# Slot counts and tag layout of the pair pipeline's SBUF tiles (adj, adjb, r/bt/nt, ant, x1), with the adjacency transpose moved to another place in the step

A Trainium2 kernel in Tile, reviewed for correctness before it was run.

## The reference

~~~python
import numpy as np
import jax
import jax.numpy as jnp
def _softmax(x, axis=-1):
    return jax.nn.softmax(x, axis=axis)
def _gelu(x):
    return jax.nn.gelu(x, approximate=True)
def _silu(x):
    return jax.nn.silu(x)
def _sigmoid(x):
    return jax.nn.sigmoid(x)
def _layernorm(x, axis=-1, eps=1e-5):
    m = jnp.mean(x, axis=axis, keepdims=True)
    v = jnp.var(x, axis=axis, keepdims=True)
    return (x - m) / jnp.sqrt(v + eps)
def _scatter_add(tgt, idx, src, axis=0):
    return tgt.at[idx].add(src)
def _segment_sum(src, seg, n):
    return jax.ops.segment_sum(src, seg, n)
kernel_name = 'mk_adj_preln_d2_adj_512_5e125e'
def setup_inputs(seed: int = 0):
    np.random.seed(seed)
    _w = jnp.asarray
    def _rec_inputs():
        import jax
        import jax.numpy as jnp
        _gk = jax.random.key(seed)
        x = 7.22e-05 + 1 * jax.random.normal(jax.random.fold_in(_gk, 1), (128, 128, 512), jnp.float32)
        _w = (1.0 + jnp.arange(128, dtype=jnp.float32)) ** -0.5
        _w = _w / _w.mean()
        _pij = jnp.clip(0.125 * _w[:, None] * _w[None, :], 0.0, 1.0)
        _a = jax.random.uniform(jax.random.fold_in(_gk, 2), (128, 128, 128)) < _pij
        _a = jnp.logical_or(_a, jnp.swapaxes(_a, -1, -2))
        _a = jnp.logical_or(_a, jnp.eye(128, dtype=bool))
        _af = _a.astype(jnp.float32)
        _af = _af * jax.random.uniform(jax.random.fold_in(_gk, 3), (128, 128, 128), jnp.float32, 0.05, 1)
        adj = _af
        return x, adj
    x, adj = _rec_inputs()
    def _L0_gnn_setup():
        import jax, jax.numpy as jnp
        import numpy as np
        EPS_LN = 1e-05
        def hypergraph_conv(x, adj, W, b):
            N, C, _ = adj.shape
            H = (adj != 0).astype(x.dtype)
            w = adj.reshape(N, -1)[:, :C]
            xw = jnp.einsum('ncd,hd->nch', x, W)
            Dn = jnp.einsum('nce,ne->nc', H, w)
            Dn = jnp.where(Dn > 0, 1.0 / Dn, 0.0)
            Be = H.sum(axis=1)
            Be = jnp.where(Be > 0, 1.0 / Be, 0.0)
            m = Be[:, :, None] * jnp.einsum('nce,nch->neh', H, xw)
            out = Dn[:, :, None] * jnp.einsum('nce,neh->nch', H, m)
            return out + b
        def layer_norm(x, g, b):
            mu = jnp.mean(x, axis=-1, keepdims=True)
            var = jnp.var(x, axis=-1, keepdims=True)
            return (x - mu) * jax.lax.rsqrt(var + EPS_LN) * g + b
        key = jax.random.key(seed)
        ks = jax.random.split(key, 4)
        N, C, Din, Dh, Dout = (16, 1024, 512, 1024, 512)
        x = jax.random.normal(ks[0], (N, C, Din), dtype=jnp.float32)
        adj = jax.random.uniform(ks[1], (N, C, C), dtype=jnp.float32, minval=0.1, maxval=1.0)
        W1 = jax.random.normal(ks[2], (Dh, Din), dtype=jnp.float32) * (1.0 / np.sqrt(Din))
        b1 = jnp.zeros((Dh,), dtype=jnp.float32)
        gamma = jnp.ones((Dh,), dtype=jnp.float32)
        beta = jnp.zeros((Dh,), dtype=jnp.float32)
        W2 = jax.random.normal(ks[3], (Dout, Dh), dtype=jnp.float32) * (1.0 / np.sqrt(Dh))
        b2 = jnp.zeros((Dout,), dtype=jnp.float32)
        return {'x': x, 'adj': adj, 'W1': W1, 'b1': b1, 'gamma': gamma, 'beta': beta, 'W2': W2, 'b2': b2}
    _L0_gnn_all = _L0_gnn_setup()
    _L0_gnn_in = {k: v for k, v in _L0_gnn_all.items() if k in ('W1', 'b1', 'gamma', 'beta', 'W2', 'b2', )}
    del _L0_gnn_all
    def _L1_gnn_setup():
        import jax, jax.numpy as jnp
        import numpy as np
        EPS = 1e-06
        key = jax.random.key(seed)
        k1, k2, k3 = jax.random.split(key, 3)
        B, N, F, O = (8, 4096, 512, 512)
        x = jax.random.normal(k1, (B, N, F), dtype=jnp.float32)
        adj = jax.random.uniform(k2, (B, N, N), dtype=jnp.float32)
        W = jax.random.normal(k3, (O, 2 * F), dtype=jnp.float32) * (1.0 / np.sqrt(2 * F))
        return {'x': x, 'adj': adj, 'W': W}
    _L1_gnn_all = _L1_gnn_setup()
    _L1_gnn_in = {k: v for k, v in _L1_gnn_all.items() if k in ('W', )}
    del _L1_gnn_all
    return {
        "x": x,
        "adj": adj,
        "L0_gnn_W1": _L0_gnn_in["W1"],
        "L0_gnn_b1": _L0_gnn_in["b1"],
        "L0_gnn_gamma": _L0_gnn_in["gamma"],
        "L0_gnn_beta": _L0_gnn_in["beta"],
        "L0_gnn_W2": _L0_gnn_in["W2"],
        "L0_gnn_b2": _L0_gnn_in["b2"],
        "L1_gnn_W": _L1_gnn_in["W"],
    }
def reference(x, adj, L0_gnn_W1, L0_gnn_b1, L0_gnn_gamma, L0_gnn_beta, L0_gnn_W2, L0_gnn_b2, L1_gnn_W):
    import jax
    import jax.numpy as jnp
    def _L0_gnn_ref(x, adj, W1, b1, gamma, beta, W2, b2):
        import jax, jax.numpy as jnp
        import numpy as np
        EPS_LN = 1e-05
        def hypergraph_conv(x, adj, W, b):
            N, C, _ = adj.shape
            H = (adj != 0).astype(x.dtype)
            w = adj.reshape(N, -1)[:, :C]
            xw = jnp.einsum('ncd,hd->nch', x, W)
            Dn = jnp.einsum('nce,ne->nc', H, w)
            Dn = jnp.where(Dn > 0, 1.0 / Dn, 0.0)
            Be = H.sum(axis=1)
            Be = jnp.where(Be > 0, 1.0 / Be, 0.0)
            m = Be[:, :, None] * jnp.einsum('nce,nch->neh', H, xw)
            out = Dn[:, :, None] * jnp.einsum('nce,neh->nch', H, m)
            return out + b
        def layer_norm(x, g, b):
            mu = jnp.mean(x, axis=-1, keepdims=True)
            var = jnp.var(x, axis=-1, keepdims=True)
            return (x - mu) * jax.lax.rsqrt(var + EPS_LN) * g + b
        h = jax.nn.relu(hypergraph_conv(x, adj, W1, b1))
        h = layer_norm(h, gamma, beta)
        y = hypergraph_conv(h, adj, W2, b2)
        return y + x
    def _L1_gnn_ref(x, adj, W):
        import jax, jax.numpy as jnp
        import numpy as np
        EPS = 1e-06
        deg = jnp.sum(adj, axis=-1, keepdims=True)
        agg = jnp.einsum('bij,bjf->bif', adj, x) / jnp.maximum(deg, EPS)
        cat = jnp.concatenate([x, agg], axis=2)
        out = jnp.einsum('bnf,of->bno', cat, W)
        return jax.nn.relu(out)
    h = jnp.maximum(_layernorm(x, axis=-1), 0.0)
    x = x + _L0_gnn_ref(h, adj, L0_gnn_W1, L0_gnn_b1, L0_gnn_gamma, L0_gnn_beta, L0_gnn_W2, L0_gnn_b2)
    h = jnp.maximum(_layernorm(x, axis=-1), 0.0)
    x = x + _L1_gnn_ref(h, adj, L1_gnn_W)
    return x
~~~

## The kernel before

This version deadlocked:

~~~text
DeadlockException: Deadlock detected!
Tile adj_t_108 (needed by I-111, InstDMACopy from kernel.py::60) is waiting for a slot of tag 'adj' of pool 'pool' (bufs=1); all of that tag's slots are held by adj_t_99.
If the tiles on a line above must be live at the same time, raise bufs= for their tag or give some of them another tag.
  line 504, in kernel: with tile.TileContext(nc) as tc:
~~~

~~~python
from contextlib import ExitStack
import concourse.bass as bass
import concourse.tile as tile
from concourse import mybir
from concourse._compat import with_exitstack
FP = mybir.dt.float32
AF = mybir.ActivationFunctionType
ALU = mybir.AluOpType
AX = mybir.AxisListType
PSUM = bass.MemoryType.PSUM
DRAM = bass.MemoryType.DRAM
EPS_LN = 1e-5
EPS_DEG = 1e-6
TINY = 1.1754943508222875e-38
@with_exitstack
def gnn_kernel(
    ctx: ExitStack,
    tc: tile.TileContext,
    x: bass.AP,
    adj: bass.AP,
    w1t: bass.AP,
    b1: bass.AP,
    gamma: bass.AP,
    beta: bass.AP,
    w2t: bass.AP,
    b2: bass.AP,
    wt: bass.AP,
    out: bass.AP,
):
    nc = tc.nc
    N, C, D = x.shape
    DH = w1t.shape[1]
    P = 128
    B = 32
    Q = P // B
    KD, KH = D // P, DH // P
    NP = N // 2
    assert C == P and D == 512 and DH == 2 * D and N % 2 == 0
    ADD, SUB, MUL, MAX = ALU.add, ALU.subtract, ALU.mult, ALU.max
    const = ctx.enter_context(tc.tile_pool(name="const", bufs=1))
    pool = ctx.enter_context(tc.tile_pool(name="pool", bufs=2))
    dram = ctx.enter_context(tc.tile_pool(name="dram", bufs=3, space=DRAM))
    psum = ctx.enter_context(tc.tile_pool(name="psum", bufs=6, space=PSUM))
    def bank(name):
        return psum.tile([P, 512], FP, tag="w", name=name)
    def small_bank(name):
        return psum.tile([P, 512], FP, tag="n", name=name, bufs=2)
    X, ADJ, ADJB = {}, {}, {}
    def load_blocks(dst, src):
        for j in range(Q):
            nc.sync.dma_start(
                out=dst[B * j : B * (j + 1)].rearrange("b g (i a) -> b g i a", a=B),
                in_=src.rearrange("g (i b) (j a) -> j b g i a", b=B, a=B)[j],
            )
    def load(p):
        pair = slice(2 * p, 2 * p + 2)
        ADJ[p] = pool.tile([P, 2, P], FP, tag="adj", name="adj_t", bufs=1)
        ADJB[p] = pool.tile([P, 2, P], FP, tag="adjb", name="adjb", bufs=1)
        X[p] = pool.tile([P, 2, D], FP, tag="x", name="x_t", bufs=4)
        nc.sync.dma_start(out=ADJ[p], in_=adj[pair].rearrange("g c e -> c g e"))
        load_blocks(ADJB[p], adj[pair])
        nc.sync.dma_start(out=X[p], in_=x[pair].rearrange("g c d -> c g d"))
    b1_bc = const.tile([P, DH], FP, name="b1_bc")
    b2_bc = const.tile([P, D], FP, name="b2_bc")
    gb = const.tile([P, 2, KH], FP, name="gb")
    eps = const.tile([P, 1], FP, name="eps")
    nc.vector.memset(eps, EPS_LN)
    def operands(tag, k, n):
        return {m: const.tile([P, k, n], FP, name=tag + m)
                for m in ("b11", "b21", "b22", "t1", "t2", "t3", "t4")}
    w1, w2, w3 = operands("w1", 2, 512), operands("w2", 4, 256), operands("w3", 2, 512)
    BLOCKS = (("b11", 0, 0), ("t3", 0, 1), ("b22", 1, 1), ("b21", 1, 0))
    def load_w1():
        for m, rows, cols in BLOCKS:
            nc.scalar.dma_start(
                out=w1[m],
                in_=w1t[256 * rows : 256 * rows + 256, 512 * cols : 512 * cols + 512]
                .rearrange("(k p) h -> p k h", p=P))
    def load_small():
        nc.sync.dma_start(out=b1_bc, in_=b1.partition_broadcast(P))
        for jj in range(Q):
            for i, v in enumerate((gamma, beta)):
                src = v.rearrange("(l a) (j h) -> j a h l", a=B, j=Q)[jj]
                for h in range(2):
                    nc.sync.dma_start(out=gb[B * jj : B * (jj + 1), i, 4 * h : 4 * h + 4],
                                      in_=src[:, h, :])
        nc.sync.dma_start(out=b2_bc, in_=b2.partition_broadcast(P))
    def load_w2():
        for jj in range(Q):
            src = w2t.rearrange("(j k a) o -> j a k o", j=Q, a=B)[jj]
            for m, rows, cols in BLOCKS:
                nc.gpsimd.dma_start(
                    out=w2[m][B * jj : B * (jj + 1)],
                    in_=src[:, 4 * rows : 4 * rows + 4, 256 * cols : 256 * cols + 256])
    def load_w3():
        for jj in range(Q):
            src = wt.rearrange("(n j k a) o -> j a n k o", n=2, j=Q, a=B)[jj]
            for m, rows, cols in BLOCKS:
                nc.gpsimd.dma_start(out=w3[m][B * jj : B * (jj + 1)],
                                    in_=src[:, cols, 2 * rows : 2 * rows + 2, :])
    def weight_sums(w, eng):
        eng.tensor_tensor(w["t1"], w["t3"], w["b11"], SUB)
        nc.gpsimd.tensor_tensor(w["t3"], w["b22"], w["t3"], SUB)
        eng.tensor_tensor(w["t2"], w["b22"], w["t1"], SUB)
        eng.tensor_tensor(w["t4"], w["b21"], w["t2"], SUB)
    c0 = const.tile([P, D], FP, name="c0")
    def prepare_w2():
        pc = small_bank("pc")
        for k in range(KH):
            betas = pool.tile([P, P], FP, tag="betas", name="betas")
            nc.vector.tensor_copy(betas, gb[:, 1, k : k + 1].to_broadcast([P, P]))
            for cols, ms in enumerate((("b11", "b21"), ("t3", "b22"))):
                nc.tensor.matmul(pc[:, 256 * cols : 256 * cols + 256], betas,
                                 w2[ms[k // 4]][:, k % 4, :], start=(k == 0 and cols == 0),
                                 stop=(k == KH - 1), skip_group_check=True)
        nc.vector.tensor_copy(c0, pc)
        for m, rows in (("t3", 0), ("b11", 0), ("b22", 1), ("b21", 1)):
            for k in range(4):
                nc.scalar.activation(w2[m][:, k, :], w2[m][:, k, :], AF.Copy,
                                     scale=gb[:, 0, 4 * rows + k : 4 * rows + k + 1])
        weight_sums(w2, nc.vector)
    def ln_stats(src, mv, tag):
        width = src.shape[-1]
        st = pool.tile([P, width // 512, 6], FP, tag=tag + "st", name="st")
        for i in range(width // 512):
            nc.vector.bn_stats(st[:, i, :], src[:, i * 512 : (i + 1) * 512])
        nc.vector.bn_aggr(mv, st.rearrange("p i s -> p (i s)"))
    def ln_scale(mv, tag):
        sd = pool.tile([P, 2], FP, tag=tag + "sd", name="sd")
        nc.scalar.activation(sd, mv[:, :, 1], AF.Sqrt, bias=eps)
        rs = pool.tile([P, 2, 2], FP, tag=tag + "rs", name="rs")
        nc.vector.reciprocal(rs[:, 0, :], sd)
        nc.vector.scalar_tensor_tensor(rs[:, 1, :], mv[:, :, 0], -1.0, rs[:, 0, :], MUL, MUL)
        return rs
    def seven(w, left, kk, n, hooks, fill):
        A, Bb, Cc = bank("pA"), bank("pB"), bank("pC")
        A, Bb, Cc = A[:, :n], Bb[:, :n], Cc[:, :n]
        def product(dst, lhs, rhs, first):
            for k in range(kk):
                nc.tensor.matmul(dst, left[lhs](k), w[rhs][:, k, :], start=(first and k == 0),
                                 stop=(k == kk - 1), skip_group_check=True)
        for name, dst, lhs, rhs, first in (
            ("p1", A, "a11", "b11", True),
            ("p2", Bb, "a12", "b21", True),
            ("p6", A, "s2", "t2", False),
            ("p5", Cc, "s1", "t1", True),
            ("p7", A, "s3", "t3", False),
            ("fill", None, None, None, None),
            ("p4", A, "a22", "t4", False),
            ("p3", Cc, "s4", "b22", False),
        ):
            if dst is None:
                for f in fill:
                    f()
            else:
                product(dst, lhs, rhs, first)
            if hooks["bg"]:
                for f in hooks["bg"].pop(0):
                    f()
            if name in hooks:
                hooks[name](A, Bb, Cc)
    MV, RS = {}, {}
    HT, ANT, SB, S, DN = ({} for _ in range(5))
    H0, L1, R, NT, L2, G, X1, H3, H3T, L3, GB, OP, PZ, PS = ({} for _ in range(14))
    def stats(p, kind, g):
        if (kind, p) not in MV:
            MV[kind, p] = pool.tile([P, 2, 2], FP, tag=f"mv{kind}", name="mv")
        src = R[p][g] if kind == 2 else (X if kind == 1 else X1)[p][:, g, :]
        ln_stats(src, MV[kind, p][:, g, :], f"l{kind}")
    def scales(p, kind):
        RS[kind, p] = ln_scale(MV.pop((kind, p)), f"l{kind}")
    def prep_adj(p):
        a = ADJ.pop(p)
        deg = pool.tile([P, 2], FP, tag="deg", name="deg")
        nc.vector.tensor_reduce(deg, a, AX.X, ADD)
        nc.vector.tensor_scalar(deg, deg, EPS_DEG, None, MAX)
        nc.vector.reciprocal(deg, deg)
        nc.vector.tensor_tensor(a, a, deg.unsqueeze(2).to_broadcast([P, 2, P]), MUL)
        d = dram.tile([2, P, P], FP, tag="and", name="an_scratch")
        nc.sync.dma_start(out=d.rearrange("g c e -> c g e"), in_=a)
        anb = pool.tile([P, 2, P], FP, tag="anb", name="anb", bufs=1)
        load_blocks(anb, d)
        ANT[p] = anb
    def prep_incidence(p, part):
        if part == 0:
            at = pool.tile([P, 2, P], FP, tag="ht", name="adjt", bufs=1)
            nc.vector.transpose(at.rearrange("p g c -> p (g c)"),
                                ADJB.pop(p).rearrange("p g c -> p (g c)"))
            SB[p] = pool.tile([P, 2, P + 1], FP, tag="sb", name="sb", bufs=1)
            nc.vector.tensor_copy(SB[p][:, :, P : P + 1], at[:, :, 0:1])
            nc.vector.tensor_scalar(at, at, 0.0, None, ALU.not_equal)
            HT[p] = at
            return
        cnt = pool.tile([P, 2], FP, tag="cnt", name="cnt")
        nc.vector.tensor_reduce(cnt, HT[p], AX.X, ADD)
        nc.vector.tensor_scalar(cnt, cnt, 1.0, None, MAX)
        nc.vector.reciprocal(cnt, cnt)
        nc.vector.tensor_tensor(SB[p][:, :, :P], HT[p], cnt.unsqueeze(2).to_broadcast([P, 2, P]), MUL)
    def prep_norm(p, g):
        rs = RS[1, p]
        if g == 0:
            H0[p] = pool.tile([P, 2, D], FP, tag="h0", name="h0", bufs=1)
        nc.scalar.activation(H0[p][:, g, :], X[p][:, g, :], AF.Relu,
                             bias=rs[:, 1, g : g + 1], scale=rs[:, 0, g : g + 1])
    def residual(p, g):
        nc.gpsimd.tensor_tensor(X[p][:, g, :], X[p][:, g, :], H0[p][:, g, :], ADD)
        nc.gpsimd.tensor_tensor(X[p][:, g, :], X[p][:, g, :], b2_bc, ADD)
    def prep_ant(p):
        anb = ANT[p]
        ANT[p] = pool.tile([P, 2, P], FP, tag="ant", name="ant", bufs=5)
        nc.vector.transpose(ANT[p].rearrange("p g c -> p (g c)"), anb.rearrange("p g c -> p (g c)"))
    def node_matrix(p):
        ps = small_bank("ps_s")
        sb, ht = SB.pop(p), HT.pop(p)
        for g in range(2):
            nc.tensor.matmul(ps[:, g * 256 : g * 256 + P + 1], ht[:, g, :], sb[:, g, :],
                             start=True, stop=True)
        v = ps.rearrange("p (g c) -> p g c", g=2)
        S[p] = pool.tile([P, 2, P], FP, tag="s", name="s", bufs=3)
        nc.scalar.activation(S[p], v[:, :, :P], AF.Copy)
        inv = pool.tile([P, 2], FP, tag="inv", name="inv")
        nc.vector.tensor_scalar(inv, v[:, :, P], TINY, None, MAX)
        nc.vector.reciprocal(inv, inv)
        DN[p] = pool.tile([P, 2], FP, tag="dinv", name="dinv", bufs=4)
        nc.vector.scalar_tensor_tensor(DN[p], v[:, :, P], 0.0, inv, ALU.is_gt, MUL)
    def left_tiles(tag, names, k):
        return {m: pool.tile([P, k, P], FP, tag=tag + m, name=tag + m, bufs=1) for m in names}
    def chunked(tiles):
        return {m: (lambda k, t=t: t[:, k, :]) for m, t in tiles.items()}
    def conv1_nodes(p):
        h = H0[p]
        pz = []
        for g in range(2):
            z = small_bank("pz")
            for k in range(KD):
                nc.tensor.matmul(z[:, k * P : (k + 1) * P], h[:, g, k * P : (k + 1) * P],
                                 S[p][:, g, :], start=True, stop=True)
            pz.append(z.rearrange("p (k c) -> p k c", k=KD))
        PZ[p] = pz
    def conv1_left(p):
        pz = PZ.pop(p)
        l = left_tiles("z", ("a11", "a12", "a22", "s1", "s2", "s3", "s4"), 2)
        nc.scalar.activation(l["a11"], pz[0][:, :2], AF.Copy)
        nc.scalar.activation(l["a22"], pz[1][:, 2:], AF.Copy)
        nc.scalar.activation(l["a12"], pz[0][:, 2:], AF.Copy)
        nc.vector.tensor_tensor(l["s1"], pz[1][:, :2], l["a22"], ADD)
        nc.vector.tensor_tensor(l["s3"], l["a11"], pz[1][:, :2], SUB)
        nc.gpsimd.tensor_tensor(l["s2"], l["s1"], l["a11"], SUB)
        nc.gpsimd.tensor_tensor(l["s4"], l["a12"], l["s2"], SUB)
        L1[p] = chunked(l)
    def conv1_weights(p, bg, fill):
        dn = DN[p]
        ra, rb = (pool.tile([P, DH], FP, tag="r", name="r", bufs=4) for _ in range(2))
        R[p] = [ra, rb]
        lo, hi = slice(0, 512), slice(512, 1024)
        da, db = dn[:, 0:1], dn[:, 1:2]
        stt = nc.vector.scalar_tensor_tensor
        def p7(A, Bb, Cc):
            nc.scalar.activation(rb[:, hi], A, AF.Copy, scale=db)
            stt(rb[:, hi], Cc, db, rb[:, hi], MUL, ADD)
            nc.gpsimd.tensor_tensor(rb[:, hi], rb[:, hi], b1_bc[:, hi], ADD)
        def p3(A, Bb, Cc):
            stt(ra[:, hi], Cc, da, ra[:, hi], MUL, ADD)
            for h in (lo, hi):
                nc.gpsimd.tensor_tensor(ra[:, h], ra[:, h], b1_bc[:, h], ADD)
        seven(w1, L1.pop(p), 2, 512, {
            "bg": bg,
            "p1": lambda A, Bb, Cc: nc.scalar.activation(ra[:, lo], A, AF.Copy, scale=da),
            "p2": lambda A, Bb, Cc: stt(ra[:, lo], Bb, da, ra[:, lo], MUL, ADD),
            "p6": lambda A, Bb, Cc: nc.scalar.activation(ra[:, hi], A, AF.Copy, scale=da),
            "p7": p7,
            "p4": lambda A, Bb, Cc: stt(rb[:, lo], A, db, b1_bc[:, lo], MUL, ADD),
            "p3": p3,
        }, fill)
    def inner_relu(p, g):
        nc.scalar.activation(R[p][g], R[p][g], AF.Relu)
    def inner_norm(p, g):
        rs = RS[2, p]
        nc.scalar.activation(R[p][g], R[p][g], AF.Identity, bias=rs[:, 1, g : g + 1],
                             scale=rs[:, 0, g : g + 1])
    def inner_transpose(p, g):
        t = pool.tile([P, Q, B, KH], FP, tag="r", name="bt", bufs=4)
        nc.vector.transpose(t.rearrange("p j b k -> p j k b"),
                            R[p][g].rearrange("p (j k b) -> p j k b", j=Q, k=KH))
        d = dram.tile([P, DH], FP, tag="nd", name="n_scratch")
        nc.sync.dma_start(out=d, in_=t.rearrange("p j b k -> p (j b k)"))
        nt = pool.tile([P, P, KH], FP, tag="r", name="nt", bufs=4)
        for jj in range(Q):
            nc.sync.dma_start(
                out=nt[B * jj : B * (jj + 1)].rearrange("a (i b) k -> a i (b k)", b=B),
                in_=d.rearrange("(i a) (j e) -> j a i e", a=B, j=Q)[jj])
        NT[p, g] = nt
    def conv2_left(p, *names):
        if p not in L2:
            L2[p] = {m: pool.tile([P, 4, P], FP, tag="n" + m, name="n" + m, bufs=1)
                     for m in ("a11", "a12", "a22", "s1", "s2", "s3", "s4")}
        l = L2[p]
        na, nb = (NT[p, g].rearrange("p c k -> p k c") if (p, g) in NT else None for g in range(2))
        tt, copy = nc.vector.tensor_tensor, nc.scalar.activation
        for m in names:
            if m == "a11":
                copy(l[m], na[:, :4], AF.Copy)
            elif m == "a12":
                copy(l[m], na[:, 4:], AF.Copy)
            elif m == "a22":
                copy(l[m], nb[:, 4:], AF.Copy)
            elif m == "s1":
                tt(l[m], nb[:, :4], nb[:, 4:], ADD)
            elif m == "s2":
                tt(l[m], l["s1"], l["a11"], SUB)
            elif m == "s3":
                tt(l[m], na[:, :4], nb[:, :4], SUB)
            elif m == "s4":
                nc.gpsimd.tensor_tensor(l[m], l["a12"], l["s2"], SUB)
    def conv2_weights(p, bg, fill):
        G[p] = g = pool.tile([P, 2, D], FP, tag="g", name="g", bufs=1)
        lo, hi = slice(0, 256), slice(256, 512)
        tt, copy = nc.vector.tensor_tensor, nc.scalar.activation
        def p7(A, Bb, Cc):
            copy(g[:, 1, hi], A, AF.Copy)
            tt(g[:, 1, hi], Cc, g[:, 1, hi], ADD)
            nc.gpsimd.tensor_tensor(g[:, 1, hi], g[:, 1, hi], c0[:, hi], ADD)
        def p3(A, Bb, Cc):
            tt(g[:, 0, hi], Cc, g[:, 0, hi], ADD)
            nc.gpsimd.tensor_tensor(g[:, 0, :], g[:, 0, :], c0, ADD)
        seven(w2, chunked(L2.pop(p)), 4, 256, {
            "bg": bg,
            "p1": lambda A, Bb, Cc: copy(g[:, 0, lo], A, AF.Copy),
            "p2": lambda A, Bb, Cc: tt(g[:, 0, lo], Bb, g[:, 0, lo], ADD),
            "p6": lambda A, Bb, Cc: copy(g[:, 0, hi], A, AF.Copy),
            "p7": p7,
            "p4": lambda A, Bb, Cc: tt(g[:, 1, lo], A, c0[:, lo], ADD),
            "p3": p3,
        }, fill)
    def conv2_nodes(p):
        g, s = G.pop(p), S.pop(p)
        for i in (1, 0):
            py = small_bank("py")
            nc.tensor.matmul(py, s[:, i, :], g[:, i, :], start=True, stop=True)
            PS[p, i] = py
    def conv2_out(p, g):
        if p not in X1:
            X1[p] = pool.tile([P, 2, D], FP, tag="x1", name="x1", bufs=3)
        nc.vector.scalar_tensor_tensor(X1[p][:, g, :], PS.pop((p, g)), DN[p][:, g : g + 1],
                                       X[p][:, g, :], MUL, ADD)
    def layer1_norm(p, g):
        rs = RS[3, p]
        if p not in H3:
            H3[p] = pool.tile([P, 2, D], FP, tag="h3", name="h3", bufs=1)
        nc.scalar.activation(H3[p][:, g, :], X1[p][:, g, :], AF.Relu,
                             bias=rs[:, 1, g : g + 1], scale=rs[:, 0, g : g + 1])
    def layer1_transpose(p, g):
        t = pool.tile([P, Q, B, KD], FP, tag="hbt", name="hbt")
        nc.vector.transpose(t.rearrange("p j b k -> p j k b"),
                            H3[p][:, g, :].rearrange("p (j k b) -> p j k b", j=Q, k=KD))
        d = dram.tile([P, D], FP, tag="hd", name="h_scratch")
        nc.sync.dma_start(out=d, in_=t.rearrange("p j b k -> p (j b k)"))
        if p not in H3T:
            H3T[p] = pool.tile([P, 2, P, KD], FP, tag="h3t", name="h3t")
        for jj in range(Q):
            nc.sync.dma_start(
                out=H3T[p][B * jj : B * (jj + 1), g].rearrange("a (i b) k -> a i (b k)", b=B),
                in_=d.rearrange("(i a) (j e) -> j a i e", a=B, j=Q)[jj])
    def layer1_left(p):
        t = H3T.pop(p)
        na, nb = (t[:, g].rearrange("p c k -> p k c") for g in range(2))
        l = left_tiles("h", ("s1", "s2", "s3", "s4"), 2)
        nc.vector.tensor_tensor(l["s1"], nb[:, :2], nb[:, 2:], ADD)
        nc.vector.tensor_tensor(l["s3"], na[:, :2], nb[:, :2], SUB)
        nc.gpsimd.tensor_tensor(l["s2"], l["s1"], na[:, :2], SUB)
        nc.gpsimd.tensor_tensor(l["s4"], na[:, 2:], l["s2"], SUB)
        L3[p] = chunked(l) | {
            "a11": lambda k: t[:, 0, :, k],
            "a12": lambda k: t[:, 0, :, 2 + k],
            "a22": lambda k: t[:, 1, :, 2 + k],
        }
    def layer1_weights(p, bg, fill):
        GB[p] = gb_t = pool.tile([P, 2, D], FP, tag="gb", name="gb_t", bufs=1)
        o = pool.tile([P, D], FP, tag="oa", name="oa", bufs=1)
        tt, copy = nc.vector.tensor_tensor, nc.scalar.activation
        def p7(A, Bb, Cc):
            copy(gb_t[:, 1, :], A, AF.Copy)
            tt(gb_t[:, 1, :], Cc, gb_t[:, 1, :], ADD)
        def p3(A, Bb, Cc):
            tt(gb_t[:, 0, :], Cc, gb_t[:, 0, :], ADD)
            OP[p] = A, Bb, o
        seven(w3, L3.pop(p), 2, 512, {
            "bg": bg,
            "p1": lambda A, Bb, Cc: copy(o, A, AF.Copy),
            "p6": lambda A, Bb, Cc: copy(gb_t[:, 0, :], A, AF.Copy),
            "p7": p7,
            "p3": p3,
        }, fill)
    def aggregate(p):
        A, Bb, o = OP[p]
        g, an = GB.pop(p), ANT.pop(p)
        nc.tensor.matmul(A, an[:, 1, :], g[:, 1, :], start=False, stop=True, skip_group_check=True)
        nc.tensor.matmul(Bb, an[:, 0, :], g[:, 0, :], start=False, stop=True, skip_group_check=True)
    def finish(p):
        A, Bb, o = OP.pop(p)
        x1 = X1[p]
        nc.vector.scalar_tensor_tensor(x1[:, 1, :], A, 0.0, x1[:, 1, :], MAX, ADD)
        nc.vector.tensor_tensor(o, Bb, o, ADD)
        nc.vector.scalar_tensor_tensor(x1[:, 0, :], o, 0.0, x1[:, 0, :], MAX, ADD)
        nc.sync.dma_start(out=out[2 * p : 2 * p + 2].rearrange("g c d -> c g d"), in_=x1)
    def at(p, f, *a):
        return [lambda: f(p, *a)] if 0 <= p < NP else []
    def run(stage, p, bg, fill):
        if 0 <= p < NP:
            stage(p, bg, fill)
            return
        for i, fs in enumerate(bg):
            for f in (fill if i == 5 else []) + fs:
                f()
    def step(t):
        run(conv1_weights, t, [
            at(t + 2, load) + at(t - 2, stats, 3, 1) + at(t - 1, conv2_left, "a11")
            + at(t - 2, stats, 3, 0),
            at(t - 2, scales, 3) + at(t - 1, conv2_left, "a12", "s3"),
            at(t - 2, layer1_norm, 1) + at(t - 1, conv2_left, "s2", "s4"),
            at(t - 2, layer1_norm, 0) + at(t - 2, layer1_transpose, 1),
            at(t - 2, layer1_transpose, 0),
            [],
            at(t - 3, finish),
            at(t - 1, conv2_left, "a22"),
        ], at(t - 3, aggregate) + at(t + 1, node_matrix))
        run(conv2_weights, t - 1, [
            at(t, inner_relu, 1) + at(t + 2, prep_adj),
            at(t, stats, 2, 1),
            at(t, inner_relu, 0) + at(t - 2, layer1_left),
            at(t + 1, prep_norm, 0) + at(t, stats, 2, 0),
            at(t, scales, 2) + at(t + 1, prep_norm, 1),
            at(t, inner_norm, 1) + at(t + 2, prep_incidence, 0),
            at(t + 1, conv1_left),
            at(t, inner_norm, 0) + at(t, inner_transpose, 1),
        ], at(t + 1, conv1_nodes))
        run(layer1_weights, t - 2, [
            at(t + 2, prep_incidence, 1) + at(t + 1, residual, 1),
            at(t, inner_transpose, 0) + at(t + 1, residual, 0),
            at(t + 2, prep_ant) + at(t + 2, stats, 1, 0),
            at(t + 2, stats, 1, 1),
            at(t + 2, scales, 1),
            [],
            at(t - 1, conv2_out, 1) + at(t - 1, conv2_out, 0),
            at(t, conv2_left, "s1"),
        ], at(t - 1, conv2_nodes))
    with tc.manual_schedule():
        load_w1()
        load(0)
        load(1)
        load_small()
        prep_incidence(0, 0)
        prep_incidence(0, 1)
        stats(0, 1, 0)
        stats(0, 1, 1)
        scales(0, 1)
        prep_norm(0, 0)
        prep_norm(0, 1)
        node_matrix(0)
        weight_sums(w1, nc.vector)
        conv1_nodes(0)
        conv1_left(0)
        load_w2()
        load_w3()
        residual(0, 1)
        residual(0, 0)
        prep_incidence(1, 0)
        prep_incidence(1, 1)
        stats(1, 1, 0)
        stats(1, 1, 1)
        scales(1, 1)
        for p in (0, 1):
            prep_adj(p)
            prep_ant(p)
        step(0)
        prepare_w2()
        weight_sums(w3, nc.gpsimd)
        for t in range(1, NP + 3):
            step(t)
_OUT = ((128, 128, 512), "float32")
def kernel(x, adj, L0_gnn_W1, L0_gnn_b1, L0_gnn_gamma, L0_gnn_beta, L0_gnn_W2, L0_gnn_b2, L1_gnn_W):
    import numpy as np
    import concourse.bacc as bacc
    from concourse.bass_utils import run_bass_kernel_spmd
    given = {
        "x": np.asarray(x),
        "adj": np.asarray(adj),
        "w1t": np.asarray(L0_gnn_W1).T,
        "b1": np.asarray(L0_gnn_b1),
        "gamma": np.asarray(L0_gnn_gamma).reshape(-1, 128).T,
        "beta": np.asarray(L0_gnn_beta).reshape(-1, 128).T,
        "w2t": np.asarray(L0_gnn_W2).T,
        "b2": np.asarray(L0_gnn_b2),
        "wt": np.asarray(L1_gnn_W).T,
    }
    nc = bacc.Bacc("TRN2", target_bir_lowering=False, num_devices=1)
    arrays, args = {}, []
    for name, a in given.items():
        a = np.ascontiguousarray(a)
        arrays[f"in_{name}_dram"] = a
        args.append(nc.dram_tensor(f"in_{name}_dram", a.shape, mybir.dt.from_np(a.dtype), kind="ExternalInput").ap())
    shape, dtype = _OUT
    args.append(nc.dram_tensor("out_dram", shape, mybir.dt.from_np(np.dtype(dtype)), kind="ExternalOutput").ap())
    with tile.TileContext(nc) as tc:
        gnn_kernel(tc, *args)
    r = run_bass_kernel_spmd(nc, [arrays], core_ids=[0])
    return r.results[0]["out_dram"]
~~~

## The change

The kernel runs 64 graph pairs through a three-stage software pipeline and uses a seven-product Winograd scheme for each weight multiplication. This version gives `adj` and `adjb` two slots so that both prologue loads can be outstanding. It splits the shared `r` tag into `r`, `bt` and `nt`. To stay inside SBUF it drops `x1` to two slots and `ant` to four, and moves `prep_ant` one step later, right after the aggregation that frees an `ant` slot.

~~~diff
--- before.py
+++ after.py
@@ -53,10 +53,10 @@
                 in_=src.rearrange("g (i b) (j a) -> j b g i a", b=B, a=B)[j],
             )
     def load(p):
         pair = slice(2 * p, 2 * p + 2)
-        ADJ[p] = pool.tile([P, 2, P], FP, tag="adj", name="adj_t", bufs=1)
-        ADJB[p] = pool.tile([P, 2, P], FP, tag="adjb", name="adjb", bufs=1)
+        ADJ[p] = pool.tile([P, 2, P], FP, tag="adj", name="adj_t")
+        ADJB[p] = pool.tile([P, 2, P], FP, tag="adjb", name="adjb")
         X[p] = pool.tile([P, 2, D], FP, tag="x", name="x_t", bufs=4)
         nc.sync.dma_start(out=ADJ[p], in_=adj[pair].rearrange("g c e -> c g e"))
         load_blocks(ADJB[p], adj[pair])
         nc.sync.dma_start(out=X[p], in_=x[pair].rearrange("g c d -> c g d"))
@@ -206,9 +206,9 @@
         nc.gpsimd.tensor_tensor(X[p][:, g, :], X[p][:, g, :], H0[p][:, g, :], ADD)
         nc.gpsimd.tensor_tensor(X[p][:, g, :], X[p][:, g, :], b2_bc, ADD)
     def prep_ant(p):
         anb = ANT[p]
-        ANT[p] = pool.tile([P, 2, P], FP, tag="ant", name="ant", bufs=5)
+        ANT[p] = pool.tile([P, 2, P], FP, tag="ant", name="ant", bufs=4)
         nc.vector.transpose(ANT[p].rearrange("p g c -> p (g c)"), anb.rearrange("p g c -> p (g c)"))
     def node_matrix(p):
         ps = small_bank("ps_s")
         sb, ht = SB.pop(p), HT.pop(p)
@@ -249,9 +249,9 @@
         nc.gpsimd.tensor_tensor(l["s4"], l["a12"], l["s2"], SUB)
         L1[p] = chunked(l)
     def conv1_weights(p, bg, fill):
         dn = DN[p]
-        ra, rb = (pool.tile([P, DH], FP, tag="r", name="r", bufs=4) for _ in range(2))
+        ra, rb = (pool.tile([P, DH], FP, tag="r", name="r") for _ in range(2))
         R[p] = [ra, rb]
         lo, hi = slice(0, 512), slice(512, 1024)
         da, db = dn[:, 0:1], dn[:, 1:2]
         stt = nc.vector.scalar_tensor_tensor
@@ -278,14 +278,14 @@
         rs = RS[2, p]
         nc.scalar.activation(R[p][g], R[p][g], AF.Identity, bias=rs[:, 1, g : g + 1],
                              scale=rs[:, 0, g : g + 1])
     def inner_transpose(p, g):
-        t = pool.tile([P, Q, B, KH], FP, tag="r", name="bt", bufs=4)
+        t = pool.tile([P, Q, B, KH], FP, tag="bt", name="bt", bufs=1)
         nc.vector.transpose(t.rearrange("p j b k -> p j k b"),
                             R[p][g].rearrange("p (j k b) -> p j k b", j=Q, k=KH))
         d = dram.tile([P, DH], FP, tag="nd", name="n_scratch")
         nc.sync.dma_start(out=d, in_=t.rearrange("p j b k -> p (j b k)"))
-        nt = pool.tile([P, P, KH], FP, tag="r", name="nt", bufs=4)
+        nt = pool.tile([P, P, KH], FP, tag="nt", name="nt")
         for jj in range(Q):
             nc.sync.dma_start(
                 out=nt[B * jj : B * (jj + 1)].rearrange("a (i b) k -> a i (b k)", b=B),
                 in_=d.rearrange("(i a) (j e) -> j a i e", a=B, j=Q)[jj])
@@ -339,9 +339,9 @@
             nc.tensor.matmul(py, s[:, i, :], g[:, i, :], start=True, stop=True)
             PS[p, i] = py
     def conv2_out(p, g):
         if p not in X1:
-            X1[p] = pool.tile([P, 2, D], FP, tag="x1", name="x1", bufs=3)
+            X1[p] = pool.tile([P, 2, D], FP, tag="x1", name="x1")
         nc.vector.scalar_tensor_tensor(X1[p][:, g, :], PS.pop((p, g)), DN[p][:, g : g + 1],
                                        X[p][:, g, :], MUL, ADD)
     def layer1_norm(p, g):
         rs = RS[3, p]
@@ -421,9 +421,9 @@
             at(t - 2, layer1_norm, 0) + at(t - 2, layer1_transpose, 1),
             at(t - 2, layer1_transpose, 0),
             [],
             at(t - 3, finish),
-            at(t - 1, conv2_left, "a22"),
+            at(t - 1, conv2_left, "a22") + at(t + 1, prep_ant),
         ], at(t - 3, aggregate) + at(t + 1, node_matrix))
         run(conv2_weights, t - 1, [
             at(t, inner_relu, 1) + at(t + 2, prep_adj),
             at(t, stats, 2, 1),
@@ -436,9 +436,9 @@
         ], at(t + 1, conv1_nodes))
         run(layer1_weights, t - 2, [
             at(t + 2, prep_incidence, 1) + at(t + 1, residual, 1),
             at(t, inner_transpose, 0) + at(t + 1, residual, 0),
-            at(t + 2, prep_ant) + at(t + 2, stats, 1, 0),
+            at(t + 2, stats, 1, 0),
             at(t + 2, stats, 1, 1),
             at(t + 2, scales, 1),
             [],
             at(t - 1, conv2_out, 1) + at(t - 1, conv2_out, 0),
@@ -468,11 +468,11 @@
         prep_incidence(1, 1)
         stats(1, 1, 0)
         stats(1, 1, 1)
         scales(1, 1)
-        for p in (0, 1):
-            prep_adj(p)
-            prep_ant(p)
+        prep_adj(0)
+        prep_ant(0)
+        prep_adj(1)
         step(0)
         prepare_w2()
         weight_sums(w3, nc.gpsimd)
         for t in range(1, NP + 3):
~~~

## The check

The check is the build for the chip, then a run in the instruction-level simulator with its race detector on. The run must end, and the outputs must be finite and agree with the reference within bounds. The ways it can end:

A. it passes
B. a data race: two accesses to the same memory (SBUF, PSUM or DRAM) that nothing orders, a PSUM bank conflict among them
C. a semaphore race: a wait that different increments can meet, or an increment or clear that is not ordered with a wait and can change what the wait sees
D. deadlock or hang: instructions wait on each other for ever, whether the build finds the cycle, the simulator stops, or the run times out
E. NaN or inf turns up in an output or on the way
F. wrong values: finite, but they differ from the reference by more than the check allows
G. a read of memory that was never written or still holds another tile's data, or an access out of bounds
H. the build refuses the kernel: no space, an operand or instruction that the hardware rules do not allow, or a check of the builder such as low-precision accumulation
I. the chip stops the program with an error

## The review, before the run

Notation: step t runs stages C1 (`conv1_weights`), C2 (`conv2_weights`) and L1 (`layer1_weights`), each with background positions 0 to 7. If a tile's predecessor in its slot has its last access earlier in program order, no slot wait can form a cycle.

**Slots that changed**
- `adj`: `load(p)` writes at step p-2 C1.0 and `prep_adj(p)` ends it at step p-2 C2.0. The prologue holds tiles 0 and 1 together. Both are finished by `prep_adj(0)` and `prep_adj(1)` before `load(2)`. Two slots suffice, so the old cycle is gone.
- `adjb`: `prep_incidence(0, 0)` and `prep_incidence(1, 0)` both precede step 0. Safe.
- `anb` (one slot): written by `prep_adj(p)` at step p-2 C2.0 and read by `prep_ant(p)` at step p-1 C1.7. The next write is step p-1 C2.0, just after that read. In the prologue, `prep_ant(1)` runs at step 0 C1.7 and `prep_adj(2)` at step 0 C2.0. Safe.
- `ant` (four): tile p is written at step p-1 C1.7 and last read by `aggregate(p)` at step p+3 C1.5. Tile p+4 is written at step p+3 C1.7, two positions later. Tight but ordered.
- `r` (two): `ra` and `rb` of p end at step p L1.1 and C2.7. The next pair starts at step p+1 C1.0.
- `bt` (one): written by the DVE and drained to DRAM inside each `inner_transpose`.
- `nt` (two): tile (p,1) is last read by `conv2_left(p, "a22")` at step p+1 C1.7. Tile (p+1,1) is written at step p+1 C2.7.
- `x1` (two): `finish(p)` with its output DMA is at step p+3 C1.6. Tile p+2 is first written by `conv2_out` at step p+3 L1.6.

**Slots that did not change**
- `x` (4), `s` (3), `dinv` (4) and the one-slot tags `ht`, `sb`, `h0`, `h3`, `g`, `gb`, `oa`, `z*`, `n*`, `h*` all end before their next first write.
- PSUM tag `w` (6): the A and Bb banks of layer 1 live until `finish` at C1.6, beside three banks of C1. That makes five, and C2 opens later.
- PSUM tag `n` (2): one or two banks are opened and drained at neighbouring positions. The total is eight banks.

**SBUF space**
- Constants: 21 operands of 4 KiB, plus `b1_bc`, `b2_bc`, `c0` and small tiles, give 94,304 bytes per partition.
- The pool comes to about 117,920 bytes with 32-byte padding.
- The sum is 212,224 bytes, against about 208 KiB that the Trainium skill's "SBUF — State Buffer" page leaves after the descriptor scratch. The margin is about 600 bytes.
- With five `ant` slots it would not fit. This deserves the least trust, because coarser padding or extra reserved constants would refuse the build.

**PSUM accumulation**
- In `seven`, A starts at p1, and p6, p7 and p4 accumulate into it. Cc starts at p5. `aggregate` adds with `start=False` to columns already written.
- In `prepare_w2` only the first matmul of the bank starts. The second column half finds cleared bits and overwrites, which is the idiom on the skill's "PSUM — Partial Sum Buffer" page.
- No GpSimd operand is in PSUM, and no vector instruction takes two PSUM tensors.

**Algebra and layout**
- `t4` is B21 - T2, so adding p4 gives C21. The other three outputs also check out.
- `nt` partition 32j+a, chunk k holds feature 256j+32k+a, matching the `w2t` and gamma/beta views. `h3t` matches `wt` with 128j+32k+a.
- `load_blocks` followed by the 32×32 transposes gives the full transpose.
- The biases, residual and degree normalisation match the reference.
- Zero degrees are guarded by `TINY`, `EPS_DEG` and `is_gt`, so no inf arises.

**Edges**
- Each background list has eight entries. Outside the range, `run` places the fill at position 5.
- Steps 64 to 66 drain pairs 61 to 63, the last with `finish(63)` at step 66.
- All cross-engine ordering is on tracked tiles, including the DRAM scratch. There are no hand-written semaphores.

Chances: A 77%, B 3%, C 1%, D 6%, E 1%, F 3%, G 1%, H 7%, I 1%.

Forecast: A

## The result

The version passed the check.

## Why

The earlier run decides the first point. With one `adj` slot, `load(0)` takes it and `load(1)` follows in code order.

The printed numbers fit a step of one load. Each load creates three tiles and six DMA instructions, so adj_t_99 of the first load is followed by adj_t_108 of the next. After that load's three tiles, 108 to 110, its first DMA is I-111. Only the prologue has two loads back to back.

The waiter, `load(1)`, stands after the holder, `load(0)`. The holder's last use, `in_=a` in `prep_adj(0)`, stands after both. So `load(1)` waited for a release that the code places behind it. Two slots give both loads a place. Inside the loop, `load(t + 2)` at C1.0 and `prep_adj(t + 2)` at C2.0 fall in the same step, so the next load follows the last use.

**`ant`, five slots to four.** Tile p is read last by `aggregate`, the fill at position 5 of C1 in step p+3. Tile p+4 is written by `at(t + 1, prep_ant)` at position 7 of the same C1. The release comes first by two positions. With the old `at(t + 2, prep_ant)`, tile p+4 was written at L1.2 of step p+2, before that read. Four slots with the old place would have made the same kind of cycle (not run).

**`anb`, one slot.** `prep_ant(t + 1)` at C1.7 reads it before `prep_adj(t + 2)` at C2.0 of step t writes it. Placing the transpose after C2.0 would have reversed this (not run).

**The prologue.** `prep_ant(1)` left the prologue when step 0 took it over. Had both stayed, `anb = ANT[p]` would have picked up the already transposed tile. The blocks would have been transposed a second time and the aggregation would have used wrong values (not run).

**`r`, `bt`, `nt`.** `rb` and `ra` are read last at C2.7 and L1.1 of step p, before the next pair's first write in step p+1. `nt` of (p, 1) is read last by `at(t - 1, conv2_left, "a22")` at C1.7 of step p+1; the next `nt` is written at C2.7.

**`x1`, three slots to two.** `finish(p)` runs at C1.6 of step p+3, and tile p+2 is first written at L1.6 of that step. Moving `finish` behind L1.6 would have needed the third slot (not run).

**Space.** Splitting `r` adds one 4 KiB tile and `adj`/`adjb` add 2 KiB. `x1` gives back 4 KiB and `ant` 1 KiB, a net increase of 1 KiB in use. The counted total is 212,224 of about 212,800 bytes. By that count, a fifth `ant` slot would have passed the limit by about 400 bytes (not run). The pass shows that the build found room.

**Not settled.** The changes went in together. No run shows whether `adj` alone would have cured the deadlock, whether one `adjb` slot would also have blocked, or whether the old shared `r` tag would have worked. The numerical margin was not printed either.

## On a chip

Nothing shown measures the accuracy of `AF.Sqrt` in `ln_scale` by itself. The Trainium skill's page "ScalarE: Activation LUTs" gives that table a 65536 ULP budget, with a measured maximum of 58 ULP over [1,2), and advises measuring it. Nothing shown reports a chip run of this kernel or its speed.

## The review in hindsight

The forecast was right. What decided it was giving most changed tags (`adj`, `ant`, `r`, `nt`, `x1`) a last read and a next first write on one scale of step, stage and position; the `adjb` entry covers the prologue alone and the `bt` entry gives no positions. The `ant` entry, "Tight but ordered", is the best case: the freeing read is at position 5 and the reusing write at position 7, which shows that the slot cut and the move of `prep_ant` belong together.

The byte count was the other deciding step. Summing the tiles as the code declares them, each padded to 32 bytes, gives 94,304 and 117,920 bytes again, and the margin rightly received the least trust.

Two closures were thinner than they look. For `anb` the prologue check names `prep_ant(1)` and `prep_adj(2)`. It skips the first reuse of the slot, by `prep_adj(1)` after `prep_ant(0)`, which the new prologue lines order correctly. For the seven-product algebra it works out one output and says that the other three "also check out" without showing them. They do: for example, the `p7` hook reads Cc while it holds only p5, before p3 is added.

## What to carry to other kernels

When a slot count is lowered, write down the last read of tile p and the first write of the tile that reuses its slot, in code order down to the position within a step. A count that is one too small can be made right by moving the producer behind the freeing read, as `ant` shows here. Count the prologue apart from the loop: the earlier deadlock came from two loads in a row that the steady loop never has. When a tag is split or given slots, add up the bytes per partition again before the build does.
